# A change to a kernel

A Trainium2 kernel in raw Bass. Each change is traced through the code before it is run; then its result is given, and at the end why.

## The inputs

From the reference program:

~~~python
kernel_name = 'mk_adaln_ffn_d1_seqx_r8_2f0212'
~~~

The reference program's inputs, by name, type and shape:

~~~text
x: float32 [128, 32, 512]
itok_B_78_3631: int32 [128]
L0_cond_log_dt: float32 [32]
L0_cond_C: float32 [32, 64, 2]
L0_cond_log_A_real: float32 [32, 64]
L0_cond_A_imag: float32 [32, 64]
L0_cond_D: float32 [32]
L0_ffn_gate_w: float32 [1376, 512]
L0_ffn_up_w: float32 [1376, 512]
L0_ffn_down_w: float32 [512, 1376]
L0_ffn_gate_w_scale: float32 []
L0_ffn_up_w_scale: float32 []
L0_ffn_down_w_scale: float32 []
L0_ffn_gate_in_scale: float32 []
L0_ffn_up_in_scale: float32 []
L0_ffn_down_in_scale: float32 []
~~~

## The kernel

This version passes the check below. Parts that the changes do not touch are left out, as marked.

~~~python
from contextlib import ExitStack
import math
import numpy as np
import concourse.bass as bass
from concourse import mybir
F32 = mybir.dt.float32
F32R = mybir.dt.float32r
BF16 = mybir.dt.bfloat16
I32 = mybir.dt.int32
U16 = mybir.dt.uint16
ALU = mybir.AluOpType
ACT = mybir.ActivationFunctionType
P = 128
B, C, L = 128, 32, 512
N = 64
I = 1376
HB = 4
NBLK = C // HB
TOK = HB * B
LB = L // P
CH = -(-I // P)
TAIL = I - (CH - 1) * P
PAIRS = (CH + 1) // 2
KA, KB = 16, 32
ANGLE, DECAY, SIN, SIN_HALF = 13, 14, 3, 7
M = KB + KA
JC = C // 2
FIRST = 2
LATE = JC - FIRST
LEN0, UNIT, STEPS = M + 1, M + 1 + 4, M + 1 + 4 + KA
CONSTS = STEPS + M
PADK = P - 1
ROW = 640
SHORT = L - P
K_GROUPS = [slice(0, FIRST), slice(FIRST, 6), slice(6, JC)]
WARM = (1, 1, 8, 2)
EARLY, MIDDLE = 2 * P, 5 * P
READ = 1
EMPTY = 2
UP20 = 2.0 ** 20
HALF_CODE = 2.0 ** -60
Y_SCALE, H_SCALE = 2.0 ** -80, 2.0 ** -20
CODE = 2.0 ** -120
CODES_PER_HIGH, MIDDLE_OF_HIGH = 2.0 ** -4, 2.0 ** -5
HIGH_PER_CODE = 16.0
LOWEST = float(0x8000 + 16 * 0x7E)
TOP = 448.0
MAGIC = 1.5 * 2.0 ** 23
# ... lines 49 to 52 left out
TURN = 6.283185
PI2_1 = 6.28125
PI2_2 = 2 * math.pi - PI2_1
PI_IN = 3.1415925
SQ = 32
SQUARES = [(i, j) for j in range(TAIL // SQ) for i in range(P // SQ)]
def width(c):
    return P if c < CH - 1 else TAIL
def pair_rows(e):
    return (P, 2) if e < PAIRS - 1 else (TAIL, 1)
def adaln_ffn_kernel(nc, xT, xn, params, scales, unit, stepped, wg_d, wu_d, wd_d, out):
    kpad = nc.dram_tensor("kpad_scratch", (C, ROW), F32, kind="Internal")
    toep_d = bass.AP(kpad, 0, [[HB * ROW, NBLK], [1, P], [ROW, HB], [1, L]])
    with ExitStack() as ctx:
        def sb(name, shape, dt=F32):
            return ctx.enter_context(nc.sbuf_tensor(name, shape, dt))
        def sem(name):
            return ctx.enter_context(nc.semaphore(name))
        def bank(name):
            return ctx.enter_context(nc.psum_tensor(name, [P, 512], F32))
        gate_ps = [bank(f"gate_ps{i}") for i in range(2)]
        up_ps = [bank(f"up_ps{i}") for i in range(2)]
        down_ps = [bank(f"down_ps{i}") for i in range(2)]
        y_ps = [bank(f"y_ps{i}") for i in range(2)]
        wg = sb("wg", [P, LB, I], BF16)
        wu = sb("wu", [P, LB, I], BF16)
        wd = sb("wd", [P, CH, L], BF16)
        prm = sb("prm", [P, 6 * JC + CONSTS])
        sl = sb("sl", [P, 6 + B])
        dsk, cst = prm[:, 5 * JC:6 * JC], prm[:, 6 * JC:]
        scl, leni = sl[:, 0:6], sl[:, 6:].bitcast(I32)
        lenf = sb("lenf", [P, B])
        mask = sb("mask", [P, LB, B])
        fac = sb("fac", [P, 10])
        R_GATE, R_UP, S_GATE, S_UP, S_DOWN, R_DOWN, T_UP, D_GATE, D_UP = range(9)
        sm = sb("sm", [P, 40, JC])
        zrow = sb("zrow", [C, P])
        toep = [sb(f"toep{i}", [P, HB, L]) for i in range(2)]
# ... lines 91 to 98 left out
        sil = [sb(f"sil{i}", [P, TOK]) for i in range(2)]
        hv = [sb(f"hv{i}", [P, 2, TOK]) for i in range(3)]
        hq = [sb(f"hq{i}", [P, CH, TOK], BF16) for i in range(2)]
        by_token = sb("by_token", [P, 1, HB * TAIL], BF16)
        turned_32 = sb("turned_32", [P, HB, TAIL], BF16)
        def inside(tile, lo, *shape):
            flat = tile[:].rearrange("p a b -> p (a b)")
            flat = flat if flat.dtype == F32 else flat.bitcast(F32)
            flat = flat[:, lo:lo + math.prod(shape)]
            if len(shape) == 3:
                return flat.rearrange("p (j t m) -> p j t m", t=shape[1], m=shape[2])
            return flat.rearrange("p (j m) -> p j m", m=shape[1])
        turns, whole = inside(res[0], 0, JC, M), inside(res[0], JC * M, JC, M)
        wave = inside(res[1], 0, JC, 2, M)
        dec = inside(hq[0], 0, JC, M)
        unit_tile = inside(hq[0], JC * M, 1, P + FIRST * KB)
        one_by_one = unit_tile[:, :, 0:P]
        dsk_first = unit_tile[:, 0, P:].rearrange("p (j b) -> p j b", b=KB)
        by_step = inside(hq[0], JC * M + P + FIRST * KB, LATE, M)[0:LATE]
        decay_t = inside(hq[0], JC * M + P + FIRST * KB + LATE * M, 1, P)[0:LATE]
        gu, gv = inside(hq[1], 0, JC, 2, KA), inside(hq[1], 2 * JC * KA, JC, 2, KA)
        gk = inside(hq[1], 4 * JC * KA, JC, 2, KA)
        krow = inside(hq[1], 6 * JC * KA, C, KB)[0:KA]
        halves = [slice(0, N), slice(N, P)]
        params_in, scales_in = sem("params_in"), sem("scales_in")
        gate_in, up_in = sem("gate_in"), sem("up_in")
        middle_in, weights_in, down_in = sem("middle_in"), sem("weights_in"), sem("down_in")
        xt_in = [sem(f"xt_in{i}") for i in range(2)]
        conv_in = [sem(f"conv_in{i}") for i in range(2)]
        copied = [sem(f"copied{i}") for i in range(2)]
        added = [sem(f"added{i}") for i in range(2)]
        xlast_in = sem("xlast_in")
        chain = sem("chain")
        zeros_set, zeros_in, k_stored = sem("zeros_set"), sem("zeros_in"), [sem(f"k_stored{i}") for i in range(len(K_GROUPS))]
        toep_first = [sem(f"toep_first{m}") for m in range(2 * HB)]
        unit_in, decay_ready, dec_ready = sem("unit_in"), sem("decay_ready"), sem("dec_ready")
        turned_ready, turned_copied, dec_arg_ready = sem("turned_ready"), sem("turned_copied"), sem("dec_arg_ready")
        angle_ready, sines_ready = sem("angle_ready"), sem("sines_ready")
        turns_ready, abs_turns_ready, wave_ready = sem("turns_ready"), sem("abs_turns_ready"), sem("wave_ready")
        g_ready, scales_ready, fac_ready = sem("g_ready"), sem("scales_ready"), sem("fac_ready")
        gain_chain, norm_ready, gain_ready = sem("gain_chain"), sem("norm_ready"), sem("gain_ready")
        k_ready, k_copied = sem("k_ready"), sem("k_copied")
        k_first = sem("k_first")
        x_high, x_split = sem("x_high"), sem("x_split")
        taps_high, taps_split = sem("taps_high"), sem("taps_split")
        gate_ready, up_ready, silu_done = sem("gate_ready"), sem("up_ready"), sem("silu_done")
        prod_done, h_coded = sem("prod_done"), sem("h_coded")
        h_bounded, hq_ready = sem("h_bounded"), sem("hq_ready")
        y_ready, yv_done, y_coded = sem("y_ready"), sem("yv_done"), sem("y_coded")
        y_bounded, yq_ready = sem("y_bounded"), sem("yq_ready")
        tail_turned, tail_moved = sem("tail_turned"), sem("tail_moved")
        down_ready, out_done, last_done = sem("down_ready"), sem("out_done"), sem("last_done")
        stored = sem("stored")
        def at_least(eng, s, v):
            if not (isinstance(v, int) and v <= 0):
                eng.wait_ge(s, v)
        def splits_to(g, pair):
            return 1 if isinstance(g, int) and g == 0 else 2 * (g - 1) + pair + 1
        def k_in_bank(i, half):
            js = K_GROUPS[i]
            bank, lo = (down_ps, gate_ps, down_ps)[i][half], (0, 0, 2 * KB)[i]
            return bank[0:KA, lo:lo + (js.stop - js.start) * KB].rearrange("p (j b) -> p j b", b=KB)
        def rows_of_k(i, half):
            return krow[:].rearrange("p (j f) b -> p j f b", f=2)[:, K_GROUPS[i], half]
        def late_half(part):
            return slice(FIRST + part * LATE // 2, FIRST + (part + 1) * LATE // 2)
        def arg_in_bank(part):
            return gate_ps[part][:, 0:LATE // 2 * M].rearrange("p (j m) -> p j m", m=M)
        def high(ap):
            return ap.bitcast(U16).rearrange("p a (b s) -> p a b s", s=2)[:, :, :, 1]
        def yq_of(par, h):
            return yq[par][:, :, :, h * B:(h + 1) * B].rearrange("p v k b -> p (v k) b")
        def hq_of(par, e):
            w, k = pair_rows(e)
            return hq[par][0:w, 2 * e:2 * e + k, :]
        def last_bank(t, cols):
            return gate_ps[0] if cols.start else (down_ps[0], down_ps[1], y_ps[0], y_ps[1])[t]
        block = ctx.enter_context(nc.Block())
        @block.sync
        def _(sp):
            sp.dma_start(prm[:], params).then_inc(params_in, 16)
            sp.dma_start(sl[:], scales).then_inc(scales_in, 16)
            sp.wait_ge(zeros_set, 1)
            sp.dma_start(bass.AP(kpad, 0, [[ROW, C], [1, PADK]]), zrow[:, 0:PADK]).then_inc(zeros_in, 16)
            sp.dma_start(unit_tile[:, 0], unit).then_inc(unit_in, 16)
            sp.dma_start(by_step, stepped).then_inc(unit_in, 16)
            def load_x_t(g, par):
                sp.dma_start(xt[par][:], xT[g]).then_inc(xt_in[par], 16)
            def load_toep(g, par):
                sp.dma_start(toep[par][:], toep_d[g]).then_inc(conv_in[par], 16)
            def copy_x(g, par):
                sp.dma_start(out[:, bass.ts(g, HB), :], xn[:, bass.ts(g, HB), :]).then_inc(copied[par], 16)
            load_x_t(0, 0)
            load_x_t(1, 1)
            def store_k(b):
                lo, n = 2 * K_GROUPS[b].start, 2 * (K_GROUPS[b].stop - K_GROUPS[b].start)
                if b:
                    sp.wait_ge(k_copied, 2 * b)
                else:
                    sp.wait_ge(k_first, 2)
                sp.dma_start(bass.AP(kpad, lo * ROW + PADK, [[KB, KA], [ROW, n], [1, KB]]),
                             krow[:, lo:lo + n, :]).then_inc(k_stored[b], 16)
            store_k(0)
            sp.wait_ge(zeros_in, 16)
            sp.wait_ge(k_stored[0], 16)
            for h in range(HB):
                sp.dma_start(toep[0][:, h], toep_d[0, :, h]).then_inc(toep_first[h], 16)
            store_k(1)
            sp.wait_ge(k_stored[1], 16)
            for h in range(HB):
                sp.dma_start(toep[1][:, h], toep_d[1, :, h]).then_inc(toep_first[HB + h], 16)
            sp.wait_ge(y_ready, HB)
            load_toep(2, 0)
            load_x_t(2, 0)
            store_k(2)
            sp.wait_ge(k_stored[2], 16)
            for g in range(NBLK - 2):
                if g + 3 < NBLK:
                    sp.wait_ge(y_ready, HB * (g + 2))
                    load_x_t(g + 3, (g + 3) % 2)
                    load_toep(g + 3, (g + 3) % 2)
                if g == 0:
                    copy_x(0, 0)
                else:
                    sp.wait_ge(added[(g - 1) % 2], 16 * ((g - 1) // 2 + 1))
                copy_x(g + 1, (g + 1) % 2)
            sp.wait_ge(y_ready, HB * (NBLK - 1))
            sp.dma_start(xt[0][:], xn[:, HB * (NBLK - 1):HB * NBLK, :]).then_inc(xlast_in, 16)
            for t, part, cols in LAST_PARTS:
                sp.wait_ge(last_done, t + part + 1)
                sp.dma_start(out[:, HB * (NBLK - 1) + t, cols], xt[0][:, t, cols]).then_inc(stored, 16)
            sp.wait_ge(stored, 16 * len(LAST_PARTS))
        @block.gpsimd
        def _(pool):
            nc.gpsimd.memset(zrow[:], 0.0).then_inc(zeros_set, 1)
            pool.wait_ge(zeros_in, 16)
            pool.wait_ge(scales_in, 16)
            pool.dma_start(wg[:, :, 0:EARLY], wg_d[:, :, 0:EARLY]).then_inc(gate_in, 16)
            pool.dma_start(wu[:, :, 0:EARLY], wu_d[:, :, 0:EARLY]).then_inc(up_in, 16)
            def s(i, n=1):
                return sm[:, i:i + n, :]
            pool.wait_ge(decay_ready, 1)
            nc.gpsimd.tensor_tensor(s(27), s(9), s(9), ALU.mult).then_inc(gain_chain, 1)
            nc.gpsimd.tensor_tensor(s(31, 2), s(37, 2), s(9).broadcast_to([P, 2, JC]), ALU.mult).then_inc(gain_chain, 1)
            pool.wait_ge(gain_chain, 1)
            nc.gpsimd.tensor_tensor(s(27), s(27), s(28), ALU.add).then_inc(norm_ready, 1)
            pool.wait_ge(gain_chain, 2)
            nc.gpsimd.tensor_tensor(s(33), s(31), s(30), ALU.subtract)
            nc.gpsimd.tensor_tensor(s(34), s(29), s(32), ALU.add).then_inc(gain_ready, 1)
            pool.wait_ge(toep_first[1], 16)
            pool.dma_start(wg[:, :, EARLY:MIDDLE], wg_d[:, :, EARLY:MIDDLE]).then_inc(middle_in, 16)
            pool.dma_start(wu[:, :, EARLY:MIDDLE], wu_d[:, :, EARLY:MIDDLE]).then_inc(middle_in, 16)
            pool.dma_start(wg[:, :, MIDDLE:], wg_d[:, :, MIDDLE:]).then_inc(weights_in, 16)
            pool.dma_start(wu[:, :, MIDDLE:], wu_d[:, :, MIDDLE:]).then_inc(weights_in, 16)
            pool.wait_ge(toep_first[2 * HB - 1], 16)
            pool.dma_start(wd[:, 0:CH - 1, :],
                           wd_d[0:(CH - 1) * P, :].rearrange("(k p) n -> p k n", p=P)).then_inc(down_in, 16)
            pool.dma_start(wd[0:TAIL, CH - 1, :], wd_d[(CH - 1) * P:I, :]).then_inc(down_in, 16)
            def move_tail(g, par):
                at_least(pool, down_ready, READ + HB * (g - 1))
                pool.wait_ge(tail_turned, g + 1)
                for i, j in SQUARES:
                    to = hq[par][SQ * j:SQ * (j + 1), CH - 1, :].rearrange("p (t b) -> p t b", t=HB)
                    nc.gpsimd.tensor_copy(to[:, :, SQ * i:SQ * (i + 1)],
                                          turned_32[SQ * i:SQ * (i + 1), :, SQ * j:SQ * (j + 1)]).then_inc(tail_moved, 1)
            def add_to_x(g, par, half):
                move_tail(g, par)
                at_least(pool, out_done, EMPTY + HB * (g + 1))
                at_least(pool, copied[par], 16 * (half + 1))
                pool.dma_start(out[:, bass.ts(g, HB), :], res[par][:], accum_op=ALU.add).then_inc(added[par], 16)
            for g in range(NBLK - 1):
                add_to_x(g, g % 2, g // 2)
            pool.wait_ge(added[0], 16 * (NBLK // 2))
            pool.wait_ge(added[1], 16 * (NBLK // 2 - 1))
        @block.scalar
        def _(act):
            act.wait_ge(zeros_set, 1)
            nc.scalar.activation(sil[0][0:C, 0:1], zrow[:, 0:1], ACT.Exp)
            act.wait_ge(params_in, 16)
            act.wait_ge(decay_ready, 1)
            for j in range(FIRST):
                nc.scalar.activation(dec[:, j], cst[:, 0:M], ACT.Exp, scale=sm[:, DECAY, j:j + 1]).then_inc(dec_ready, 1)
            act.wait_ge(turned_ready, 1)
            nc.scalar.copy(decay_t[:, 0], y_ps[0][0:LATE, 0:P]).then_inc(turned_copied, 1)
            act.wait_ge(angle_ready, 1)
            nc.scalar.activation(sm[:, SIN, :], sm[:, ANGLE, :], ACT.Sin)
            nc.scalar.activation(sm[:, SIN_HALF, :], sm[:, ANGLE, :], ACT.Sin, scale=0.5).then_inc(sines_ready, 1)
            def waves(i):
                js = K_GROUPS[i]
                act.wait_ge(turns_ready, i + 1)
                nc.scalar.activation(whole[:, js], turns[:, js], ACT.Abs).then_inc(abs_turns_ready, 1)
                nc.scalar.activation(wave[:, js, 1], turns[:, js], ACT.Sin, scale=-TURN)
                act.wait_ge(abs_turns_ready, i + 1)
                nc.scalar.activation(wave[:, js, 0], whole[:, js], ACT.Sin, bias=cst[:, M:M + 1],
                                     scale=-TURN).then_inc(wave_ready, 1)
            def copy_k(i):
                for half in range(2):
                    act.wait_ge(k_ready, 2 * i + half + 1)
                    nc.scalar.copy(rows_of_k(i, half), k_in_bank(i, half)).then_inc(k_copied, 1)
            waves(0)
            for part in range(2):
                act.wait_ge(dec_arg_ready, part + 1)
                nc.scalar.activation(dec[:, late_half(part)], arg_in_bank(part), ACT.Exp).then_inc(dec_ready, 1)
            act.wait_ge(fac_ready, 1)
            nc.scalar.activation(sil[0][:, 0:1], fac[:, 0:1], ACT.Silu)
            waves(1)
            waves(2)
            copy_k(1)
            def high_x(g, par, half, pair):
                at_least(act, xt_in[par], 16 * (half + 1))
                at_least(act, y_ready, HB * (g - 1) + 2 * pair + 2)
                nc.scalar.copy(xh[pair][:], xt[par][:, 2 * pair:2 * pair + 2]).then_inc(x_high, 1)
            def high_taps(g, par, half, pair):
                at_least(act, conv_in[par], 16 * half)
                at_least(act, y_ready, HB * (g - 1) + 2 * pair + 2)
                nc.scalar.copy(th[pair][:], toep[par][:, 2 * pair:2 * pair + 2, 0:SHORT]).then_inc(taps_high, 1)
            def code_y(g, par, h):
                m = HB * g + h
                at_least(act, yv_done, m + 1)
                at_least(act, up_ready, CH * (g - 1))
                values = high(yv[h % 2][:]).rearrange("p v (k b) -> p (v k) b", k=LB)
                nc.scalar.activation(yq_of(par, h).bitcast(U16), values, ACT.Copy, bias=MIDDLE_OF_HIGH,
                                     scale=CODES_PER_HIGH).then_inc(y_coded, 1)
            def code_h(g, par, e, n):
                w, k = pair_rows(e)
                at_least(act, prod_done, n)
                if e == 0:
                    at_least(act, down_ready, READ + HB * (g - 1))
                nc.scalar.activation(hq_of(par, e).bitcast(U16), high(hv[e % 3][0:w, 0:k]), ACT.Copy,
                                     bias=MIDDLE_OF_HIGH, scale=CODES_PER_HIGH).then_inc(h_coded, 1)
            def code_tail(n):
                at_least(act, prod_done, n)
                nc.scalar.activation(by_token[:].bitcast(U16), high(hv[(PAIRS - 1) % 3][:, 0:1, 0:HB * TAIL]), ACT.Copy,
                                     bias=MIDDLE_OF_HIGH, scale=CODES_PER_HIGH).then_inc(h_coded, 1)
            def down_scaled(g, par, half, t):
                if t == 0:
                    at_least(act, copied[par], 16 * (half + 1))
                at_least(act, down_ready, READ + HB * g + t + 1)
                from_bank = y_ps[t % 2] if isinstance(g, int) and g == NBLK - 2 and t >= 2 else down_ps[t % 2]
                nc.scalar.activation(res[par][:, t, :], from_bank[:], ACT.Copy,
                                     scale=fac[:, S_DOWN:S_DOWN + 1]).then_inc(out_done, 1)
            def slots(g, par, half, first, ahead):
                splits = FIRST_SPLITS if first else SPLITS
                for c in range(CH):
                    n = CH * g + c
                    b = (par + c) % 2
                    w, cols = (P, HB * TAIL) if ahead and c == CH - 1 else (width(c), TOK)
                    at_least(act, gate_ready, n + 1)
                    at_least(act, prod_done, n - 1)
                    nc.scalar.activation(sil[b][0:w, 0:cols], gate_ps[b][0:w, 0:cols], ACT.Silu,
                                         scale=fac[0:w, S_GATE:S_GATE + 1]).then_inc(silu_done, 1)
                    if c in OUT_SLOTS[:-1] and not first:
                        down_scaled(g - 1, 1 - par, half - (1 - par), OUT_SLOTS.index(c))
                    if c == 1 and not first:
                        code_tail(n - 1)
                    if c and c % 2 == 0:
                        code_h(g, par, c // 2 - 1, n)
                    if ahead and c in CODE_PLAN:
                        code_y(g + 1, 1 - par, CODE_PLAN[c])
                    if ahead == 2 and c in splits:
                        high_x(g + 2, par, half + 1, splits[c])
                    if ahead == 2 and c - 1 in splits:
                        high_taps(g + 2, par, half + 1, splits[c - 1])
                    if c == OUT_SLOTS[-1] and not first:
                        down_scaled(g - 1, 1 - par, half - (1 - par), HB - 1)
            act.wait_ge(scales_ready, 1)
            def high_x_first(g, pair):
                act.wait_ge(xt_in[g], 16)
                at_least(act, y_ready, HB * g)
                nc.scalar.copy(xh[pair][:], xt[g][:, 2 * pair:2 * pair + 2]).then_inc(x_high, 1)
            def high_taps_first(g, pair):
                act.wait_ge(toep_first[HB * g + 2 * pair], 16)
                act.wait_ge(toep_first[HB * g + 2 * pair + 1], 16)
                nc.scalar.copy(th[pair][:], toep[g][:, 2 * pair:2 * pair + 2, 0:SHORT]).then_inc(taps_high, 1)
            high_x_first(0, 1)
            high_taps_first(0, 1)
            code_y(0, 0, 0)
            code_y(0, 0, 1)
            code_y(0, 0, 2)
            high_x_first(1, 1)
            code_y(0, 0, 3)
            high_taps_first(1, 1)
            copy_k(2)
            slots(0, 0, 0, True, 2)
            for stored_k in k_stored:
                act.wait_ge(stored_k, 16)
            for j in range((NBLK - 4) // 2):
                slots(2 * j + 1, 1, j, False, 2)
                slots(2 * j + 2, 0, j + 1, False, 2)
            slots(NBLK - 3, 1, NBLK // 2 - 2, False, 2)
            slots(NBLK - 2, 0, NBLK // 2 - 1, False, 1)
            slots(NBLK - 1, 1, NBLK // 2 - 1, False, 0)
            code_h(NBLK - 1, 1, PAIRS - 1, CH * NBLK)
        @block.tensor
        def _(pe):
            pe.wait_ge(params_in, 16)
            def unit_terms(i):
                js = K_GROUPS[i]
                for half in range(2):
                    row = slice(N * half, N * half + 1)
                    unit_row = cst[row, UNIT:UNIT + KA]
                    if i == 0:
                        nc.tensor.matmul(k_in_bank(0, half), unit_row, dsk_first[row], start=True, stop=False)
                    else:
                        nc.tensor.matmul(k_in_bank(i, half)[:, :, 0], unit_row, dsk[row, js],
                                         start=False, stop=True).then_inc(k_ready, 1)
            def k_of(i):
                js = K_GROUPS[i]
                pe.wait_ge(g_ready, i + 1)
                for j in range(js.start, js.stop):
                    for t in range(2):
                        for half, rows in enumerate(halves):
                            last = i == 0 and j == js.stop - 1 and t == 1
                            mm = nc.tensor.matmul(k_in_bank(i, half)[:, j - js.start], gk[rows, j, t],
                                                  wave[rows, j, t, 0:KB], start=(i > 0 and j == js.start and t == 0),
                                                  stop=last)
                            if last:
                                mm.then_inc(k_ready, 1)
                if i:
                    unit_terms(i)
            def warm_small(count):
                for n in range(count):
                    nc.tensor.matmul(y_ps[n % 2][:, 0:6 * JC + CONSTS], prm[:, 0:P], prm[:], start=True, stop=True)
            def warm(count):
                for n in range(count):
                    nc.tensor.matmul(y_ps[n % 2][:], wg[:, 0, 0:P], wg[:, 0:2, 0:EARLY], start=True, stop=True)
            pe.wait_ge(unit_in, 32)
            pe.wait_ge(decay_ready, 1)
            nc.tensor.matmul(y_ps[0][0:LATE, 0:P], sm[:, DECAY, FIRST:], one_by_one[:, 0], start=True,
                             stop=True).then_inc(turned_ready, 1)
            pe.wait_ge(turned_copied, 1)
            for part in range(2):
                js = slice(part * LATE // 2, (part + 1) * LATE // 2)
                nc.tensor.matmul(arg_in_bank(part), decay_t[:, 0], by_step[:, js], start=True,
                                 stop=True).then_inc(dec_arg_ready, 1)
            unit_terms(0)
            warm_small(WARM[0])
            k_of(0)
            warm_small(WARM[1])
            pe.wait_ge(gate_in, 16)
            warm(WARM[2])
            k_of(1)
            warm(WARM[3])
            def conv_whole(g, h):
                pe.wait_ge(toep_first[HB * g + h], 16)
                if h == 0:
                    pe.wait_ge(xt_in[g], 16)
                at_least(pe, yv_done, HB * g + h - 1)
                for d in (0, 1, 3, 2):
                    last = nc.tensor.matmul(y_ps[h % 2][:, d * P:L], toep[g][:, h, d * P:(d + 1) * P],
                                            xt[g][:, h, 0:L - d * P], start=(d == 0), stop=(d == 2))
                last.then_inc(y_ready, 1)
            def conv_low_taps_last(g, h):
                pair, q = h // 2, h % 2
                pe.wait_ge(x_split, splits_to(g, pair))
                pe.wait_ge(taps_high, splits_to(g, pair))
                pe.wait_ge(yv_done, HB * g + h - 1)
                for taps, xs in ((th, xh), (th, xl), (toep, xt), (tl, xh)):
                    if taps is tl:
                        pe.wait_ge(taps_split, splits_to(g, pair))
                    for d in (3,) if taps is toep else (0, 1, 2):
                        cols, rest = slice(d * P, (d + 1) * P), slice(0, L - d * P)
                        ch = (g, h) if taps is toep else (pair, q)
                        last = nc.tensor.matmul(y_ps[q][:, d * P:L], taps[ch[0]][:, ch[1], cols], xs[ch[0]][:, ch[1], rest],
                                                start=(taps is th and xs is xh and d == 0), stop=(taps is tl and d == 2))
                last.then_inc(y_ready, 1)
            def conv(g, par, h, distances):
# ... lines 466 to 471 left out
                for d in distances:
                    cols, rest = slice(d * P, (d + 1) * P), slice(0, L - d * P)
                    if d == 3:
                        nc.tensor.matmul(y_ps[q][:, 3 * P:L], toep[par][:, h, cols], xt[par][:, h, rest],
                                         start=False, stop=False)
                        continue
                    for n, (taps, xs) in enumerate(((th, xh), (th, xl), (tl, xh))):
                        last = nc.tensor.matmul(y_ps[q][:, d * P:L], taps[pair][:, q, cols], xs[pair][:, q, rest],
                                                start=(d == 0 and n == 0), stop=(d == 2 and n == 2))
                if d == 2:
                    last.then_inc(y_ready, 1)
            def down_part(g, par, c):
                for t, k in DOWN_ORDER[HB * c:HB * (c + 1)]:
# ... lines 485 to 489 left out
                    if k == 0:
                        at_least(pe, out_done, EMPTY + HB * g + t - 1)
                    mm = nc.tensor.matmul(down_ps[t % 2][:], hq[par][0:w, k, t * P:(t + 1) * P],
                                          wd[0:w, k, :], start=(k == 0), stop=(k == CH - 1))
                    if k == CH - 1:
                        mm.then_inc(down_ready, 1)
            def wide_down_part(g, par, c):
                lo = sum(WIDE_COUNTS[:c])
                for t, k in WIDE_ORDER[lo:lo + WIDE_COUNTS[c]]:
                    w = width(k)
                    if t == 0 and k == CH - 1:
# ... lines 501 to 505 left out
                    if k == 0 and t >= 2:
                        pe.wait_ge(yv_done, HB * NBLK)
                    mm = nc.tensor.matmul((y_ps if t >= 2 else down_ps)[t % 2][:], hq[par][0:w, k, t * P:(t + 1) * P],
                                          wd[0:w, k, :], start=(k == 0), stop=(k == CH - 1))
                    if k == CH - 1:
                        mm.then_inc(down_ready, 1)
            def by_channels(h, last):
                pe.wait_ge(yq_ready, last + 1)
                cols = slice(h * B, (last + 1) * B)
                for c in range(2):
                    for ps, wt, version, ready in ((gate_ps, wg, 0, gate_ready), (up_ps, wu, 1, up_ready)):
                        for k in range(LB):
                            mm = nc.tensor.matmul(ps[c][:, cols], wt[:, k, c * P:(c + 1) * P],
                                                  yq[0][:, version, k, cols], start=(k == 0), stop=(k == LB - 1))
                        if last == HB - 1:
                            mm.then_inc(ready, 1)
            def beside(g, par, c, down, ahead):
                for step, h, distances in (CONV_PLAN if down else FIRST_CONV_PLAN).get(c, ()):
                    if step <= ahead:
                        conv(g + step, (par + step) % 2, h, distances)
                if down and not ahead:
                    wide_down_part(g - 1, 1 - par, c)
                elif down:
                    down_part(g - 1, 1 - par, c)
            def tail_by_token(par, b):
                for ps, wt, version, ready in ((gate_ps, wg, 0, gate_ready), (up_ps, wu, 1, up_ready)):
                    for t in range(HB):
                        for k in range(LB):
                            mm = nc.tensor.matmul(ps[b][:, t * TAIL:(t + 1) * TAIL], yq[par][:, version, k, t * P:(t + 1) * P],
                                                  wt[:, k, (CH - 1) * P:], start=(k == 0), stop=(k == LB - 1))
                    mm.then_inc(ready, 1)
            def slots(g, par, down, ahead):
                for c in range(CH):
                    n = CH * g + c
                    b = (par + c) % 2
                    w = width(c)
                    if not (isinstance(n, int) and n < 2):
                        if c * P == MIDDLE and not down:
                            pe.wait_ge(weights_in, 32)
                        at_least(pe, silu_done, n - 1)
                        at_least(pe, prod_done, n - 1)
                        if ahead and c == CH - 1:
                            tail_by_token(par, b)
                            beside(g, par, c, down, ahead)
                            continue
                        for lo, hi in (((0, HB - 1), (HB - 1, HB)) if c == 0 else ((0, HB),)):
                            if c == 0 and hi == HB:
                                beside(g, par, c, down, ahead)
                            if c == 0:
                                at_least(pe, yq_ready, HB * g + hi)
                            cols = slice(lo * B, hi * B)
                            for ps, wt, version, ready in ((gate_ps, wg, 0, gate_ready), (up_ps, wu, 1, up_ready)):
                                for k in range(LB):
                                    mm = nc.tensor.matmul(ps[b][0:w, cols], wt[:, k, c * P:c * P + w],
                                                          yq[par][:, version, k, cols], start=(k == 0), stop=(k == LB - 1))
                                if hi == HB:
                                    mm.then_inc(ready, 1)
                    if c or not down:
                        beside(g, par, c, down, ahead)
            conv_whole(0, 0)
            conv_whole(0, 1)
            conv_low_taps_last(0, 2)
            conv_low_taps_last(0, 3)
            k_of(2)
            pe.wait_ge(k_copied, 2)
            pe.wait_ge(up_in, 16)
            by_channels(0, 1)
            conv_whole(1, 0)
            conv_whole(1, 1)
            by_channels(2, 3)
            pe.wait_ge(middle_in, 32)
            slots(0, 0, False, 2)
            pe.wait_ge(k_copied, 2 * (len(K_GROUPS) - 1))
            pe.wait_ge(down_in, 32)
            with pe.Fori(0, (NBLK - 4) // 2) as j:
                slots(2 * j + 1, 1, True, 2)
                slots(2 * j + 2, 0, True, 2)
            slots(NBLK - 3, 1, True, 2)
            slots(NBLK - 2, 0, True, 1)
            slots(NBLK - 1, 1, True, 0)
            full = slice(0, L)
            for t, chunks, cols in ((0, range(6), full), (1, range(6), full), (0, range(6, 8), full), (1, range(6, 8), full),
                                    (2, range(6), full), (0, range(8, CH), full), (1, range(8, CH), full),
                                    (2, range(6, CH), full), (3, range(CH), slice(0, 3 * P)),
                                    (3, range(CH), slice(3 * P, L))):
                for k in chunks:
                    w = width(k)
                    if t == 0:
                        pe.wait_ge(hq_ready, PAIRS * (NBLK - 1) + k // 2 + 1)
                    if k == 0:
                        pe.wait_ge(out_done, EMPTY + HB * (NBLK - 2) + t + 1)
                    mm = nc.tensor.matmul(last_bank(t, cols)[:, cols], hq[1][0:w, k, t * P:(t + 1) * P],
                                          wd[0:w, k, cols], start=(k == 0), stop=(k == CH - 1))
                    if k == CH - 1:
                        mm.then_inc(down_ready, 1)
        @block.vector
        def _(dve):
            v = nc.vector
            done = [0]
            def did(ins):
                done[0] += 1
                ins.then_inc(chain, 1)
                return done[0]
            def after(tag):
                dve.wait_ge(chain, tag)
            def link(ins):
                after(did(ins))
            def s(i, n=1):
                return sm[:, i:i + n, :]
            def f(i):
                return fac[:, i:i + 1]
            def sc(i):
                return scl[:, i:i + 1]
            v.memset(fac[:], 0.0).then_inc(out_done, EMPTY)
            dve.wait_ge(params_in, 16)
            pr = prm[:, 0:5 * JC].rearrange("p (f h) -> p f h", f=5)
            ai, cc = pr[:, 2:3, :], pr[:, 3:5, :]
            dt, ar, decay = s(8), s(9), s(DECAY)
# ... lines 624 to 628 left out
            def both(ap):
                return ap.broadcast_to([P, 2, JC])
            ex, ek, er, eq, two_k = pr[:, 0:2, :], s(0, 2), s(2, 2), s(4, 2), s(6, 2)
            e = did(v.tensor_scalar(ex, ex, -87.0, 88.0, ALU.max, ALU.min))
# ... lines 633 to 673 left out
            after(a)
            a = did(v.tensor_scalar(s(17), s(15), float(KB), None, ALU.mult))
            dve.wait_ge(decay_ready, 1)
            b = did(v.tensor_scalar(x, decay, -87.0, None, ALU.max))
            def in_steps(ap):
                return ap.rearrange("p j (t m) -> p j t m", m=KA)
            def tau_by_j(js):
                return r[:, :, js].rearrange("p t (j o) -> p j t o", o=1).broadcast_to([P, js.stop - js.start, 3, KA])
            def steps(js):
                table = cst[:, STEPS:CONSTS].rearrange("p (o t m) -> p o t m", o=1, m=KA)
                return table.broadcast_to([P, js.stop - js.start, 3, KA])
            def decayed(i):
                js = K_GROUPS[i]
                n = js.stop - js.start
                dve.wait_ge(wave_ready, i + 1)
                dve.wait_ge(dec_ready, FIRST if i == 0 else FIRST + 2)
                return did(v.tensor_tensor(wave[:, js], wave[:, js],
                                           dec[:, js].rearrange("p j (t m) -> p j t m", t=1).broadcast_to([P, n, 2, M]),
                                           ALU.mult))
# ... lines 693 to 755 left out
            def pair_by_j(ap, js, m):
                n = js.stop - js.start
                return ap[:, :, js].rearrange("p (o t) j -> p j t o", t=1).broadcast_to([P, n, 2, m])
            def g_of(i):
                js = K_GROUPS[i]
                w = damped[i]
                after(a)
                after(w)
                v.tensor_tensor(gu[:, js], wave[:, js, :, KB:], pair_by_j(s(38), js, KA), ALU.mult)
                w = did(v.tensor_tensor(gv[:, js], wave[:, js, :, KB:], pair_by_j(s(39), js, KA), ALU.mult))
                after(w)
                v.tensor_tensor(gk[:, js, 0], gu[:, js, 0], gv[:, js, 1], ALU.add)
                v.tensor_tensor(gk[:, js, 1], gv[:, js, 0], gu[:, js, 1], ALU.subtract).then_inc(g_ready, 1)
            g_of(0)
            js = K_GROUPS[1]
# ... lines 771 to 773 left out
            w = did(v.tensor_scalar(whole[:, js], turns[:, js], MAGIC, MAGIC, ALU.add, ALU.subtract))
            for half in range(2):
                dve.wait_ge(k_ready, half + 1)
                v.tensor_copy(rows_of_k(0, half), k_in_bank(0, half)).then_inc(k_first, 1)
            after(w)
            v.tensor_tensor(turns[:, js], turns[:, js], whole[:, js], ALU.subtract).then_inc(turns_ready, 1)
            js = K_GROUPS[2]
            w = did(v.tensor_tensor(in_steps(turns[:, js]), tau_by_j(js), steps(js), ALU.mult))
            after(last)
            v.tensor_scalar(mask[:, 0, :], lenf[:], cst[:, LEN0:LEN0 + 1], HALF_CODE, ALU.is_gt, ALU.mult)
            after(w)
            w = did(v.tensor_scalar(whole[:, js], turns[:, js], MAGIC, MAGIC, ALU.add, ALU.subtract))
            v.tensor_scalar(mask[:, 1, :], lenf[:], cst[:, LEN0 + 1:LEN0 + 2], HALF_CODE, ALU.is_gt, ALU.mult)
            after(w)
            v.tensor_tensor(turns[:, js], turns[:, js], whole[:, js], ALU.subtract).then_inc(turns_ready, 1)
            damped.append(decayed(1))
            g_of(1)
            v.tensor_scalar(mask[:, 2, :], lenf[:], cst[:, LEN0 + 2:LEN0 + 3], HALF_CODE, ALU.is_gt, ALU.mult)
            v.tensor_scalar(mask[:, 3, :], lenf[:], cst[:, LEN0 + 3:LEN0 + 4], HALF_CODE, ALU.is_gt, ALU.mult).then_inc(scales_ready, 1)
            damped.append(decayed(2))
            g_of(2)
            dve.wait_ge(scales_ready, 1)
            masked = mask[:].rearrange("p k b -> p (k b)")
            def low_x(g, pair):
                at_least(dve, x_high, splits_to(g, pair))
                v.tensor_tensor(xl[pair][:], xt[g % 2][:, 2 * pair:2 * pair + 2], xh[pair][:].bitcast(F32),
                                ALU.subtract).then_inc(x_split, 1)
            def low_taps(g, pair):
                at_least(dve, taps_high, splits_to(g, pair))
                v.tensor_tensor(tl[pair][:], toep[g % 2][:, 2 * pair:2 * pair + 2, 0:SHORT], th[pair][:].bitcast(F32),
                                ALU.subtract).then_inc(taps_split, 1)
            def scale_y(g, h):
                m = HB * g + h
                q = h % 2
                at_least(dve, y_ready, m + 1)
                at_least(dve, y_coded, m - 1)
                v.scalar_tensor_tensor(yv[q][:, 0, :], y_ps[q][:], f(D_GATE), masked, ALU.mult, ALU.mult)
                v.scalar_tensor_tensor(yv[q][:, 1, :], y_ps[q][:], f(D_UP), masked, ALU.mult,
                                       ALU.mult).then_inc(yv_done, 1)
            def bound_y(g, par, h):
                at_least(dve, y_coded, HB * g + h + 1)
                codes = yq_of(par, h).bitcast(U16)
                v.tensor_scalar(codes, codes, HIGH_PER_CODE, LOWEST, ALU.mult, ALU.min).then_inc(y_bounded, 1)
            def finish_y(g, par, h):
                at_least(dve, y_bounded, HB * g + h + 1)
                v.tensor_scalar(yq_of(par, h), yq_of(par, h), Y_SCALE / CODE, TOP * Y_SCALE, ALU.mult,
                                ALU.min).then_inc(yq_ready, 1)
            def product(n, m, par, c, by_tokens):
                b = (par + c) % 2
                w, cols = (P, HB * TAIL) if by_tokens else (width(c), TOK)
                at_least(dve, silu_done, n + 1)
                at_least(dve, up_ready, n + 1)
                if c % 2 == 0:
                    at_least(dve, h_coded, m - 2)
                v.scalar_tensor_tensor(hv[c // 2 % 3][0:w, c % 2, 0:cols], sil[b][0:w, 0:cols], fac[0:w, S_UP:S_UP + 1],
                                       up_ps[b][0:w, 0:cols], ALU.mult, ALU.mult).then_inc(prod_done, 1)
            def bound_h(m, par, e):
                at_least(dve, h_coded, m + 1)
                codes = hq_of(par, e).bitcast(U16)
                v.tensor_scalar(codes, codes, HIGH_PER_CODE, LOWEST, ALU.mult, ALU.min).then_inc(h_bounded, 1)
            def finish_h(m, par, e):
                at_least(dve, h_bounded, m + 1)
                v.tensor_scalar(hq_of(par, e), hq_of(par, e), H_SCALE / CODE, TOP * H_SCALE, ALU.mult,
                                ALU.min).then_inc(hq_ready, 1)
            def bound_tail(g):
                at_least(dve, h_coded, PAIRS * (g + 1))
                codes = by_token[:].bitcast(U16)
                v.tensor_scalar(codes, codes, HIGH_PER_CODE, LOWEST, ALU.mult, ALU.min).then_inc(h_bounded, 1)
            def finish_tail(g):
                at_least(dve, h_bounded, PAIRS * (g + 1))
                v.tensor_scalar(by_token[:], by_token[:], H_SCALE / CODE, TOP * H_SCALE, ALU.mult,
                                ALU.min).then_inc(hq_ready, 1)
            def turn_tail(g):
                at_least(dve, hq_ready, PAIRS * (g + 1))
                at_least(dve, tail_moved, len(SQUARES) * g)
                v.transpose(turned_32[:].rearrange("p t i -> p (t i)"), by_token[:, 0]).then_inc(tail_turned, 1)
            def residual(t, ps, part, cols):
                if t == 0:
                    dve.wait_ge(xlast_in, 16)
                dve.wait_ge(down_ready, READ + HB * (NBLK - 1) + t + part + 1)
                v.scalar_tensor_tensor(xt[0][:, t, cols], ps[:, cols], f(S_DOWN), xt[0][:, t, cols],
                                       ALU.mult, ALU.add).then_inc(last_done, 1)
            def slots(g, par, ahead, first):
                splits = FIRST_SPLITS if first else SPLITS
                for c in range(CH):
                    n = CH * g + c
                    m = PAIRS * g + c // 2
                    product(n, m, par, c, ahead and c == CH - 1)
                    if c == 1 and not first:
                        bound_tail(g - 1)
                        finish_tail(g - 1)
                    if ahead and c in SCALE_PLAN:
                        scale_y(g + 1, SCALE_PLAN[c])
                    if c and c % 2 == 0:
                        bound_h(m - 1, par, c // 2 - 1)
                    if ahead and c in FINISH_PLAN:
                        bound_y(g + 1, 1 - par, FINISH_PLAN[c])
                    if c == 1 and not first:
                        turn_tail(g - 1)
                    if c and c % 2 == 0:
                        finish_h(m - 1, par, c // 2 - 1)
                    if ahead and c in FINISH_PLAN:
                        finish_y(g + 1, 1 - par, FINISH_PLAN[c])
                    if ahead == 2 and c - 1 in splits:
                        low_x(g + 2, splits[c - 1])
                    if ahead == 2 and c - 2 in splits:
                        low_taps(g + 2, splits[c - 2])
                    if c == CH - 1 and ahead == 2:
                        scale_y(g + 2, 0)
# ... lines 883 to 898 left out
            low_taps(1, 1)
            dve.wait_ge(k_ready, 2 * len(K_GROUPS))
            slots(0, 0, 2, True)
            for g in range(1, NBLK - 2):
# ... lines 903 to 910 left out
CONV_PLAN = {
# ... lines 912 to 915 left out
FIRST_CONV_PLAN = {**CONV_PLAN, 0: [], 1: [(1, 2, [0, 1, 3])], 2: [(1, 2, [2])], 3: [(1, 3, [0])]}
SCALE_PLAN = {0: 1, 3: 2, 5: 3}
CODE_PLAN = {0: 0, 1: 1, 4: 2, 6: 3}
FINISH_PLAN = {1: 0, 2: 1, 5: 2, 7: 3}
SPLITS, FIRST_SPLITS = {2: 0, 7: 1}, {3: 0, 7: 1}
OUT_SLOTS = [5, 7, 9, 10]
DOWN_ORDER = [(t, k) for tiles, chunks in (((0, 1), range(6)), ((0, 1), range(6, CH)), ((2, 3), range(CH)))
              for t in tiles for k in chunks]
WIDE_ORDER = [(t, k) for chunks in (range(6), range(6, CH)) for t in range(HB) for k in chunks]
WIDE_COUNTS = [4, 8, 6, 6, 5, 4, 4, 3, 2, 2, 0]
LAST_PARTS = [(0, 0, slice(0, L)), (1, 0, slice(0, L)), (2, 0, slice(0, L)),
              (HB - 1, 0, slice(0, 3 * P)), (HB - 1, 1, slice(3 * P, L))]
def trig_constants():
    t = np.zeros((P, CONSTS), np.float32)
    t[:, 0:KB] = np.arange(KB)
    t[:, KB:M] = KB * np.arange(KA)
    t[:, M] = math.pi / 2
    t[:, LEN0:UNIT] = np.arange(P)[:, None] + P * np.arange(LB)[None, :]
    t[:, STEPS:] = np.concatenate([np.arange(KB), np.arange(KA)]) / (2 * math.pi)
    t[0, UNIT] = t[N, UNIT] = 1.0
    return t
def kernel(**inputs):
# ... lines 938 to 943 left out
    def by_channel(z):
        return z.reshape(JC, 2, N).transpose(1, 2, 0).reshape(P, JC)
# ... lines 946 to 957 left out
    def by_k(w):
        return w.T.reshape(LB, P, I).transpose(1, 0, 2)
# ... lines 960 to 965 left out
    args = [nc.dram_tensor(k, z.shape, mybir.dt.from_np(z.dtype), kind="ExternalInput").ap() for k, z in arrays.items()]
    args.append(nc.dram_tensor("out", (B, C, L), F32, kind="ExternalOutput").ap())
# ... lines 968 to 971 left out
~~~

## The check

Each version is built for the chip and then run in the instruction-level simulator with its race detector on. The run must end, and the outputs must be finite and agree with the reference within bounds. A version can fail by a data race, a semaphore race, a deadlock, NaN or inf, wrong values, a read of memory that it has not written, or a refusal by the build. The simulator fills memory that was never written with NaN and refuses most reads of bytes that still belong to an earlier tile. The race detector takes semaphore waits and drains, with what follows from them, as order. Queue order serves between TensorE's matmuls and transposes, except in the row-tile case below; on another engine it does not order a compute instruction's write after an earlier compute instruction's read, whatever the distance. It also counts as data races, when nothing orders them, two engines on one PSUM bank and 32-partition quadrant, reads included; two matmuls from different row tiles of one tiling mode into one bank and quadrant; and two Pool instructions in which different Q7 cores both read or both write the same 16 partitions, the cores being counted from each operand's start partition. A wait on an engine's compute instruction covers its earlier compute instructions. Most reads of SBUF or PSUM bytes last written under another tensor's name are refused, padding included.

## Change 1, to the kernel above

~~~diff
--- before.py
+++ after.py
@@ -120,6 +120,8 @@
         gk = inside(hq[1], 4 * JC * KA, JC, 2, KA)
         krow = inside(hq[1], 6 * JC * KA, C, KB)[0:KA]
         halves = [slice(0, N), slice(N, P)]
+        last_group = [slice(6, 11), slice(11, JC)]
+        wave_by_half = [inside(hv[i], 0, 5 * 2 * 2, KB) for i in range(2)]
         params_in, scales_in = sem("params_in"), sem("scales_in")
         gate_in, up_in = sem("gate_in"), sem("up_in")
         middle_in, weights_in, down_in = sem("middle_in"), sem("weights_in"), sem("down_in")
@@ -139,6 +141,8 @@
         gain_chain, norm_ready, gain_ready = sem("gain_chain"), sem("norm_ready"), sem("gain_ready")
         k_ready, k_copied = sem("k_ready"), sem("k_copied")
         k_first = sem("k_first")
+        unit_added = sem("unit_added")
+        halves_zero, halves_set = sem("halves_zero"), sem("halves_set")
         x_high, x_split = sem("x_high"), sem("x_split")
         taps_high, taps_split = sem("taps_high"), sem("taps_split")
         gate_ready, up_ready, silu_done = sem("gate_ready"), sem("up_ready"), sem("silu_done")
@@ -156,10 +160,12 @@
             return 1 if isinstance(g, int) and g == 0 else 2 * (g - 1) + pair + 1
         def k_in_bank(i, half):
             js = K_GROUPS[i]
-            bank, lo = (down_ps, gate_ps, down_ps)[i][half], (0, 0, 2 * KB)[i]
+            bank, lo = (down_ps, gate_ps)[i][half], 0
             return bank[0:KA, lo:lo + (js.stop - js.start) * KB].rearrange("p (j b) -> p j b", b=KB)
         def rows_of_k(i, half):
             return krow[:].rearrange("p (j f) b -> p j f b", f=2)[:, K_GROUPS[i], half]
+        def last_k_in_bank(part):
+            return down_ps[part][0:KA, 2 * KB:2 * KB + 5 * 2 * KB].rearrange("p (j f b) -> p j f b", f=2, b=KB)
         def late_half(part):
             return slice(FIRST + part * LATE // 2, FIRST + (part + 1) * LATE // 2)
         def arg_in_bank(part):
@@ -231,6 +237,8 @@
         @block.gpsimd
         def _(pool):
             nc.gpsimd.memset(zrow[:], 0.0).then_inc(zeros_set, 1)
+            for part in range(2):
+                nc.gpsimd.memset(wave_by_half[part], 0.0).then_inc(halves_zero, 1)
             pool.wait_ge(zeros_in, 16)
             pool.wait_ge(scales_in, 16)
             pool.dma_start(wg[:, :, 0:EARLY], wg_d[:, :, 0:EARLY]).then_inc(gate_in, 16)
@@ -250,6 +258,12 @@
             pool.dma_start(wu[:, :, EARLY:MIDDLE], wu_d[:, :, EARLY:MIDDLE]).then_inc(middle_in, 16)
             pool.dma_start(wg[:, :, MIDDLE:], wg_d[:, :, MIDDLE:]).then_inc(weights_in, 16)
             pool.dma_start(wu[:, :, MIDDLE:], wu_d[:, :, MIDDLE:]).then_inc(weights_in, 16)
+            pool.wait_ge(halves_zero, 2)
+            pool.wait_ge(g_ready, 3)
+            for part, js in enumerate(last_group):
+                for half, rows in enumerate(halves):
+                    to = wave_by_half[part][rows].rearrange("p (j t f) b -> p (j t) f b", t=2, f=2)[:, :, half]
+                    nc.gpsimd.tensor_copy(to, wave[rows, js, :, 0:KB].rearrange("p j t b -> p (j t) b")).then_inc(halves_set, 1)
             pool.wait_ge(toep_first[2 * HB - 1], 16)
             pool.dma_start(wd[:, 0:CH - 1, :],
                            wd_d[0:(CH - 1) * P, :].rearrange("(k p) n -> p k n", p=P)).then_inc(down_in, 16)
@@ -291,6 +305,11 @@
                 act.wait_ge(abs_turns_ready, i + 1)
                 nc.scalar.activation(wave[:, js, 0], whole[:, js], ACT.Sin, bias=cst[:, M:M + 1],
                                      scale=-TURN).then_inc(wave_ready, 1)
+            def copy_last_k():
+                for part, js in enumerate(last_group):
+                    act.wait_ge(k_ready, 4 + part + 1)
+                    to = krow[:].rearrange("p (j f) b -> p j f b", f=2)[:, js]
+                    nc.scalar.copy(to, last_k_in_bank(part)).then_inc(k_copied, 1)
             def copy_k(i):
                 for half in range(2):
                     act.wait_ge(k_ready, 2 * i + half + 1)
@@ -378,7 +397,7 @@
             high_x_first(1, 1)
             code_y(0, 0, 3)
             high_taps_first(1, 1)
-            copy_k(2)
+            copy_last_k()
             slots(0, 0, 0, True, 2)
             for stored_k in k_stored:
                 act.wait_ge(stored_k, 16)
@@ -402,6 +421,23 @@
                     else:
                         nc.tensor.matmul(k_in_bank(i, half)[:, :, 0], unit_row, dsk[row, js],
                                          start=False, stop=True).then_inc(k_ready, 1)
+            def unit_term(part, js, half):
+                row = slice(N * half, N * half + 1)
+                return nc.tensor.matmul(last_k_in_bank(part)[:, :, half, 0], cst[row, UNIT:UNIT + KA], dsk[row, js],
+                                        start=False, stop=(half == 1))
+            def last_k():
+                pe.wait_ge(g_ready, 3)
+                for part, js in enumerate(last_group):
+                    pe.wait_ge(halves_set, 2 * part + 2)
+                    for j in range(js.start, js.stop):
+                        for t in range(2):
+                            n = 2 * (2 * (j - js.start) + t)
+                            nc.tensor.matmul(last_k_in_bank(part)[:, j - js.start], gk[:, j, t],
+                                             wave_by_half[part][:, n:n + 2], start=(j == js.start and t == 0), stop=False)
+                    unit_term(part, js, 0).then_inc(unit_added, 1)
+                for part, js in enumerate(last_group):
+                    pe.wait_ge(unit_added, part + 1)
+                    unit_term(part, js, 1).then_inc(k_ready, 1)
             def k_of(i):
                 js = K_GROUPS[i]
                 pe.wait_ge(g_ready, i + 1)
@@ -566,7 +602,7 @@
             conv_whole(0, 1)
             conv_low_taps_last(0, 2)
             conv_low_taps_last(0, 3)
-            k_of(2)
+            last_k()
             pe.wait_ge(k_copied, 2)
             pe.wait_ge(up_in, 16)
             by_channels(0, 1)
~~~

### Trace

1. The diff in order.
   - Names: `last_group` = j 6..10 and 11..15. `wave_by_half` = views of `hv[0]` and `hv[1]`, [P, 20, 32].
   - Semaphores `unit_added`, `halves_zero`, `halves_set`.
   - `k_in_bank` loses its third entry. `last_k_in_bank(part)` = `down_ps[part]`, partitions 0..15, columns 64..383, as (j, f, b).
   - Pool: two memsets early; later two waits and four copies from `wave`.
   - ACT: `copy_last_k` replaces `copy_k(2)`.
   - PE: `last_k` and `unit_term` replace `k_of(2)`.

2. Shapes. `inside(hv[i], 0, 5*2*2, KB)` takes 640 of 1024 floats per partition, so it is in bounds and no SBUF is added. Bank columns: 64 + 320 = 384, within 512. Each part has 5 j, and `n = 2*(2*(j-start)+t)` runs 0, 2, 4, ..., 18 for j=start..start+4, so slice `n:n+2` ends at 20. The rhs is [128, 2, 32], the output [16, 2, 32], the weights `gk[:, j, t]` [128, 16]. These agree, and 64 columns lie in one bank.

3. Do the values stay the same? Rows 0..63 are copied to f=0 and rows 64..127 to f=1; the other quarters stay zero from the memset. The full contraction over 128 rows then gives, for f=0, only rows 0..63 of `gk` times `wave`, and for f=1 only rows 64..127. That equals the old per-half sums, and the finite `gk` of the other half is multiplied by 0. Channel 2j+f matches `krow` read as `(j f)`. `unit_term` adds `dsk` at b=0 of its own half. The arithmetic is equal.

4. Pool operand layouts. `to` merges j (step 128) and t (step 64, count 2); the source merges j (step 96) and t (step 48, count 2). Both merge exactly, giving [64, 10, 32] on each side. All are fp32 in SBUF, with partitions starting at 0 or 64 and carried by dim 0. Pool touches no PSUM here.

5. Does the Pool copy read finished `wave` data? `pool.wait_ge(g_ready, 3)` is met by the last instruction of `g_of(2)`, which ran after `after(w)` on `damped[2]`, the in-place decay of group 2. The decay itself waited `wave_ready` 3. So ACT's and DVE's writes to j 6..15 come before the copies.

6. Can Pool cores collide? The memsets write 128 partitions, cores 4..7 holding 64..127. A copy starting at partition 64 uses cores 0..3 there. `pool.wait_ge(halves_zero, 2)` stands between them, covering both memsets. As to reads, the earlier `tensor_tensor` calls read `sm` with cores 4..7 on 64..127; their `gain_ready` has its consumer in left-out DVE lines, so it is not visible as a direct edge, but the gain results can only feed `s(38)` and `s(39)` used by `g_of`, before `g_ready`. Among the four copies, rows 0..63 and 64..127 are both served by cores 0..3 with a constant assignment. `move_tail` later uses other cores on 96..127, but it waits `tail_turned`, which follows `halves_set`, PE, `gate_ready`, ACT and DVE. That place is ordered.

7. `halves_set` counts: part 0 gives 1, 2; part 1 gives 3, 4. PE waits 2 then 4, from increments of one engine in FIFO order, and the second wait covers part 1's pair. Part 0's matmuls read `hv[0]` while Pool writes `hv[1]`: separate tiles.

8. Row tiles in PSUM. Old code kept each half in its own bank; now half 0 (row partition 0) and half 1 (row partition 64) both write `down_ps[part]`. Are these one-row matmuls concurrent? Half 0 does `.then_inc(unit_added, 1)`, and half 1 is preceded by `pe.wait_ge(unit_added, part + 1)`. For part 0 the value 1 comes from part 0's own half 0, since matmuls of one tile complete in order; for part 1 the value is 2. Between half 1 of part 0 and half 0 of part 1 the banks differ. The 128-row matmuls use all 128 rows, a different tiling mode from the one-row ones, and queue order serves there.

9. Older writes into the same banks. `unit_terms(0)` and `k_of(0)` wrote `down_ps[1]` from row 64, and now part 1's `unit_term` half 0 writes it from row 0. DVE waited `k_ready` 1 and 2, copied both banks with `k_first`, and only afterwards raised `g_ready` to 3; `last_k` waits that. So both row-tile order and DVE's reads are closed by `pe.wait_ge(g_ready, 3)`.

10. Accumulation bits. `start` is set only for the first j at t=0, clearing the bank's bits on quadrant 0. For j=6, t=0 overwrites and t=1 adds; for j=7, t=0 finds clear bits and overwrites, t=1 adds; j=10 likewise. Both unit terms find set bits and add. Group 0's columns 0..63 are already copied. No other group is open in these banks.

11. `k_ready`: 2 from group 0, 2 from `unit_terms(1)`, then 5 and 6 from half 1 of parts 0 and 1. `copy_last_k` waits 5 then 6. On 5 ACT reads `down_ps[0]` while PE may write `down_ps[1]`: different banks. Half 0's term of that bank is covered through `unit_added`. DVE's wait for `2 * len(K_GROUPS)` = 6 is met.

12. `k_copied`: `copy_k(1)` gives 2, `copy_last_k` gives 2, total 4. `store_k(2)` waits 4 and stores channels 12..31, exactly both parts. PE's later wait for 4 before `down_part` still holds.

13. Who reuses the borrowed tiles? `hv[0]` and `hv[1]` are first written by `product`, after DVE's `k_ready` 6, which covers PE's reads. Pool's writes to `hv` come before those reads. `res[1]`, holding `wave`, is overwritten by `down_scaled` much later, behind ACT's `k_ready` waits and thus behind `halves_set` 4. `gk` and `krow` lie in `hq[1]`; ACT waits every `k_stored` before g=1 codes. The left-out setup lines could use `hv` as scratch, but no printed line does.

14. Deadlock? Pool now stalls on `g_ready` 3 before issuing `wd`. The gain results, gate, up and middle loads are all issued earlier. `g_of(2)` needs ACT waves, decays and PE's group 0, none needing `wd` or the copies. PE's `last_k` needs Pool's copies, whose earlier `toep_first[1]` wait needs only `store_k(0)`, fed by `k_first`. `down_in` is waited by PE after `slots(0, ...)`. `toep_first[7]` comes from SP after `k_copied` 2, produced by ACT before `last_k`. There is no cycle.

15. Weighing. The riskiest new access is two row tiles adding into one bank, closed by `pe.wait_ge(unit_added, part + 1)`; next is Pool's change of core on partitions 64..127 after the memsets, closed by `pe`-independent `pool.wait_ge(halves_zero, 2)`. Counts, shapes and lifetimes agree. What remains uncertain is unseen use of `hv` and the hidden wait on `gain_ready`. The forecast is that the version passes.

Verdict before the run: it passes the check (chance of passing: 85 in 100).

### Result

The version passed the check. It also gave the right result on a Trainium2 chip.

## Why change 1 passed

A near version failed with a data race:

~~~text
PsumBankConflict: PSUM bank conflict (core 0): PE WRITE(down_ps0) and the earlier PE WRITE(down_ps0) both use PSUM bank 4, partitions 0-31, and nothing orders them: the earlier instruction is PE instruction #82 and engine PE is only synchronized with PE instructions through #51. PSUM collision: two Tensor Engine matmuls from different row tiles (stationary operands at SBUF partitions 0 and 64, tiling mode 32x32) write the same PSUM bank quadrant (partitions 0-15 and 0-15) without ordering. The PE array runs different row tiles of one tiling mode concurrently; on trn2 this is NRT error 1004 (PSUM_COLLISION) at 4 or more fp32 columns per matmul and silently wrong sums at 1-2 columns.
[cut]
~~~

From that version to this one:

~~~diff
--- before.py
+++ after.py
@@ -142,4 +142,5 @@
         k_ready, k_copied = sem("k_ready"), sem("k_copied")
         k_first = sem("k_first")
+        unit_added = sem("unit_added")
         halves_zero, halves_set = sem("halves_zero"), sem("halves_set")
         x_high, x_split = sem("x_high"), sem("x_split")
@@ -421,4 +422,8 @@
                         nc.tensor.matmul(k_in_bank(i, half)[:, :, 0], unit_row, dsk[row, js],
                                          start=False, stop=True).then_inc(k_ready, 1)
+            def unit_term(part, js, half):
+                row = slice(N * half, N * half + 1)
+                return nc.tensor.matmul(last_k_in_bank(part)[:, :, half, 0], cst[row, UNIT:UNIT + KA], dsk[row, js],
+                                        start=False, stop=(half == 1))
             def last_k():
                 pe.wait_ge(g_ready, 3)
@@ -430,9 +435,8 @@
                             nc.tensor.matmul(last_k_in_bank(part)[:, j - js.start], gk[:, j, t],
                                              wave_by_half[part][:, n:n + 2], start=(j == js.start and t == 0), stop=False)
-                    for half in range(2):
-                        row = slice(N * half, N * half + 1)
-                        mm = nc.tensor.matmul(last_k_in_bank(part)[:, :, half, 0], cst[row, UNIT:UNIT + KA], dsk[row, js],
-                                              start=False, stop=(half == 1))
-                    mm.then_inc(k_ready, 1)
+                    unit_term(part, js, 0).then_inc(unit_added, 1)
+                for part, js in enumerate(last_group):
+                    pe.wait_ge(unit_added, part + 1)
+                    unit_term(part, js, 1).then_inc(k_ready, 1)
             def k_of(i):
                 js = K_GROUPS[i]
~~~

The likeliest break was the last group's two unit terms. For each part, `unit_term(part, js, 0)` has its operands at partition 0 and `unit_term(part, js, 1)` at partition 64, so they are different row tiles. Both now write `down_ps[part]`, partitions 0-15, five fp32 columns each. The columns differ by `half`, but the rule goes by bank and 32-partition quadrant, so this gives no protection. Queue order does not serve across row tiles of one tiling mode either; the message, the stated check and the Trainium skill on PSUM collisions agree on this.

The near version issued both halves back to back in `for half in range(2)`. Its message names two PE writes to `down_ps0`, stationary operands at partitions 0 and 64, mode 32x32; the earlier write is PE instruction #82, while PE is synchronized with its own instructions only through #51. The pair is part 0's two unit terms: the only one-row matmul from partition 64 into `down_ps[0]` is part 0's half 1, and 81 matmuls come before part 0's half 0 in the PE stream, which makes that one #82.

Here half 0 carries `.then_inc(unit_added, 1)`, and `pe.wait_ge(unit_added, part + 1)` stands before half 1. Part 0 needs 1 and part 1 needs 2, so each wait covers its own bank's half 0. Older writes to these banks from the other row tile (`unit_terms(0)`, `k_of(0)`) are closed by `pe.wait_ge(g_ready, 3)`: DVE passed its `k_ready` waits and copied both banks before its third `g_ready` increment.

The trace in hindsight. The forecast was right. Step 8 decided it, with step 9 closing the older writes from group 0; the near version's message confirms the hazard of step 8. Step 14 is false in "needs only `store_k(0)`": before the `toep_first` loads SP also waits with `sp.wait_ge(zeros_in, 16)`, whose DMA follows `zeros_set`. Both come early, so no cycle arises. The pass settles, for the checker, the doubts about unseen use of `hv` and the hidden consumer of `gain_ready`. Steps 6 and 13 rested partly on left-out lines. The right result on the chip is a separate run.

To carry over. When matmuls of one tiling mode whose operands start at different row tiles are moved into one PSUM bank and quadrant, check for a semaphore wait or an explicit drain between them, even if their columns are disjoint and both are on the TensorE queue. Check older writes left in that bank by the other row tile as well.
